# A change to a kernel

A Trainium2 kernel in raw Bass. Each change is traced through the code before it is run; then its result is given, and at the end why.

## The inputs

From the reference program:

~~~python
kernel_name = 'mk_audio_tower_d1_tok_audfeat256_r4_bad35e'
~~~

The reference program's inputs, by name, type and shape:

~~~text
x: float32 [64, 4, 256]
L0_tok_W1: float32 [64, 4]
L0_tok_b1: float32 [64]
L0_tok_W2: float32 [64, 64]
L0_tok_b2: float32 [64]
L0_tok_W3: float32 [64, 4]
L0_tok_b3: float32 [64]
L0_tok_W4: float32 [64, 64]
L0_tok_b4: float32 [64]
L0_attn_Wq: float32 [64, 64]
L0_attn_bq: float32 [64]
L0_attn_Wk: float32 [64, 64]
L0_attn_bk: float32 [64]
L0_attn_Wv: float32 [64, 64]
L0_attn_bv: float32 [64]
L0_attn_Wg: float32 [64, 192]
L0_attn_bg: float32 [192]
L0_attn_input_bias: float32 [64]
L0_attn_norm_scale: float32 [64]
L0_ffn_Wr: float32 [64, 8]
L0_ffn_br: float32 [8]
L0_ffn_W1: float32 [8, 64, 64]
L0_ffn_b1: float32 [8, 64]
L0_ffn_g1: float32 [8, 64]
L0_ffn_be1: float32 [8, 64]
L0_ffn_m1: float32 [8, 64]
L0_ffn_v1: float32 [8, 64]
L0_ffn_W2: float32 [8, 64, 64]
L0_ffn_b2: float32 [8, 64]
L0_ffn_g2: float32 [8, 64]
L0_ffn_be2: float32 [8, 64]
L0_ffn_m2: float32 [8, 64]
L0_ffn_v2: float32 [8, 64]
L0_ffn_Wo: float32 [8, 64, 64]
L0_ffn_bo: float32 [8, 64]
~~~

## The kernel

This version passes the check below. Parts that the changes do not touch are left out, as marked.

~~~python
from contextlib import ExitStack
import concourse.bass as bass
from concourse import mybir
F32 = mybir.dt.float32
ALU = mybir.AluOpType
ACT = mybir.ActivationFunctionType
AX_X = mybir.AxisListType.X
P = 128
D = 64
T = 256
NB = 64
GB = 8
SB = GB // 2
G = NB // GB
PC = SB * T
HC = PC // 2
C = 128
REF = 0.45
# ... lines 19 to 34 stand in the diff
def build(nc, x, tok_W1, tok_b1, tok_W2, tok_b2, tok_W3, tok_b3, tok_W4, tok_b4, Wq, bq, Wk, bk, Wv, bv,
          Wg, bg, input_bias, norm_scale, Wr, br, W1, b1, g1, be1, m1, v1, W2, b2, g2, be2, m2, v2, Wo, bo, out):
    with ExitStack() as ctx:
        def sb(name, shape):
            return ctx.enter_context(nc.sbuf_tensor(name, shape, F32))
        def sem(name):
            return ctx.enter_context(nc.semaphore(name))
        ident = sb("ident", [P, P])
        mean_mat = sb("mean_mat", [P, P])
        center_mat = sb("center_mat", [P, P])
# ... lines 45 to 51 stand in the diff
        fw1 = sb("fw1", [P, EP, P])
# ... lines 53 to 60 left out
        col2 = sb("col2", [P, 8])
# ... lines 62 to 65 left out
        HH = sb("HH", [P, NB // 2 * T])
# ... lines 67 to 78 stand in the diff
        LF_UT = sb("LF_UT", [P, PC])
        LI = sb("LI", [P, PC])
        NN = sb("NN", [P, PC])
        K = sb("K", [P, PC])
        H2_4 = sb("H2_4", [P, PC])
# ... lines 84 to 90 stand in the diff
        ends = sb("ends", [P, GB])
        lam = sb("lam", [P, GB])
        SQL = sb("SQL", [P, PC])
        RSL = sb("RSL", [P, PC])
        zeros = sb("zeros", [P, C])
        wide_f = sb("wide_f", [P, 2])
# ... lines 97 to 111 stand in the diff
        wb = NN[:, :].rearrange("p (t c) -> p t c", t=2)
# ... lines 113 to 119 left out
        TBALL = ctx.enter_context(nc.psum_tensor("TB", [P, 2048], F32))
# ... lines 121 to 130 stand in the diff
        def hs(h):
            return slice(HC * h, HC * h + HC)
        def tc(j):
            return slice(512 * j, 512 * j + 512)
        def rowsof(ap, c=T):
            return ap.rearrange("p (n c) -> p n c", c=c)
        def hh(a, h):
            return HH[:, bass.ds(a * PC + HC * h, HC)]
        def xn2(a, h):
            return XN2[:, bass.ds(a * PC + HC * h, HC)]
        def col(name):
            i = ROWS.index(name)
            return cols[:, i:i + 1]
# ... lines 144 to 155 stand in the diff
        mask_ready = sem("mask_ready")
        mats = sem("mats")
        setup_mm = sem("setup_mm")
        setup_out = sem("setup_out")
        derived = sem("derived")
# ... lines 161 to 166 left out
        rows_out = sem("rows_out")
# ... lines 168 to 174 stand in the diff
            "o_abs", "o_exp", "o_log", "sp_out", "ee_out", "et_out",
# ... lines 176 to 184 left out
        def after(engine, semaphore, count):
            if not isinstance(count, int) or count > 0:
                engine.wait_ge(semaphore, count)
        range_min, range_mm, range_all, wide_ready = (sem(n) for n in ("range_min", "range_mm", "range_all", "wide_ready"))
        feat_cleared, hr_cleared = sem("feat_cleared"), sem("hr_cleared")
# ... lines 190 to 192 left out
        def settle(engine, it, mix, att, late):
# ... lines 194 to 200 stand in the diff
            engine.wait_ge(wide_ready, 1)
            wide = engine.value_load(wide_i[:, :], min_val=0, max_val=1)
            with engine.If(wide != 0):
# ... lines 204 to 210 left out
                if again:
# ... lines 212 to 236 stand in the diff
                    sp.dma_start(wproj[half[h], i, :], w).then_inc(att_loaded, 16)
# ... lines 238 to 240 left out
            for dst, vs in ((v_rows, (v1, v2)), (g_rows, (g1, g2))):
                for i, v in enumerate(vs):
# ... lines 243 to 257 stand in the diff
                    sp.wait_ge(b["tr_out"], 2 * g + f + 1)
# ... lines 259 to 262 left out
            for f in range(2):
                sp.wait_ge(stored[f], 64 * G)
# ... lines 265 to 277 stand in the diff
            nc.gpsimd.memset(ones_row[:, :], 1.0).then_inc(cleared, 1)
# ... lines 279 to 300 left out
            def turn(it, att, late, plain=False):
# ... lines 302 to 310 left out
                if att:
                    pool.wait_ge(s["m_out"], SB * a + SB)
# ... lines 313 to 321 stand in the diff
                    nc.gpsimd.tensor_tensor(LI[:, :], LI[:, :], NC_[:, :], ALU.add).then_inc(s["ar_out"], 1)
# ... lines 323 to 349 left out
            def clear_feat():
# ... lines 351 to 358 stand in the diff
                after(pool, b["res"], 2 * F - 3)
# ... lines 360 to 362 left out
        def _(act):
            act.wait_ge(w_cleared, 1)
            for h in range(2):
                act.dma_start(w2_raw[half[h], D * h:D * h + D], tok_W2).then_inc(mix_loaded, 16)
# ... lines 367 to 395 stand in the diff
                        act.wait_ge(ahead["l1_mm"], 2 * (done + i) + k + 1)
# ... lines 397 to 404 left out
            def turn(it, mix, att, late, plain=False):
# ... lines 406 to 408 left out
                last_late = it == G + 1 and not plain
# ... lines 410 to 424 stand in the diff
                        nc.scalar.activation(SQL[:, hs(h)], HR[:, hs(h)], ACT.Square).then_inc(s["sqo_out"], 1)
# ... lines 426 to 432 stand in the diff
                        nc.scalar.activation(RS_FS[:, hs(h)], QB[h][:, :], ACT.Ln, bias=TOK_EPS)\
                            .then_inc(s["rs_ln"], 1)
                    for h in range(2):
                        act.wait_ge(s["rs_ln"], 2 * a + h + 1)
                        nc.scalar.activation(RS_FS[:, hs(h)], RS_FS[:, hs(h)], ACT.Exp, scale=-0.5)\
# ... lines 438 to 456 stand in the diff
                        nc.scalar.activation(LI[:, hs(h)], QB[h][:, :], ACT.Tanh, bias=bias_i, scale=0.1)\
# ... lines 458 to 472 left out
                if late:
                    for h in range(2):
                        act.wait_ge(s["rr_ln"], 2 * l + h + 1)
# ... lines 476 to 482 stand in the diff
                        nc.scalar.activation(V[:, hs(h)], QB[2 + h][:, :], ACT.Identity, bias=col("bv"))\
# ... lines 484 to 488 left out
# ... lines 489 to 502 stand in the diff
                        nc.scalar.activation(SQL[:, hs(h)], QB[2 + h][:, :], ACT.Square).then_inc(s["sq2_out"], 1)
# ... lines 504 to 511 left out
                if att:
# ... lines 513 to 518 left out
                    nc.scalar.activation(SQ[:, :], SQ[:, :], ACT.Ln, bias=1.0).then_inc(s["o_log"], 1)
# ... lines 520 to 526 stand in the diff
                        nc.scalar.activation(RSL[:, hs(h)], QB[2 + h][:, :], ACT.Ln, bias=TOK_EPS)\
# ... lines 528 to 532 left out
                if last:
# ... lines 534 to 546 stand in the diff
                        nc.scalar.activation(NN[:, hs(h)], QB[2 + h][:, :], ACT.Square).then_inc(s["den_sq"], 1)
# ... lines 548 to 553 left out
                if att:
# ... lines 555 to 567 stand in the diff
# ... lines 568 to 593 left out
        def _(pe):
            pe.wait_ge(id_ready, 2)
            for _ in range(N_WARM):
                pe.matmul(QB[0][:, 0:P], ident[:, :], ident[:, :], start=True, stop=True)
# ... lines 598 to 617 stand in the diff
# ... lines 618 to 648 left out
            def values(a, n):
# ... lines 650 to 653 left out
                for c, w in ((0, T), (1, C)):
                    for k in range(2):
                        mm = pe.matmul(QB[n][half[k], T * c:T * c + w],
# ... lines 657 to 668 stand in the diff
# ... lines 669 to 689 left out
            def turn(it, mix, att, late, plain=False):
                a, l = it - 1, it - 2
                gm, ga, gl = (it - G, a - G, l - G) if plain else (it, a, l)
                last = it == G and not plain
# ... lines 694 to 715 stand in the diff
                        pe.wait_ge(s["sq_out"], 2 * a + h + 1)
                        pe.matmul(QB[h][:, :], mean_mat[:, :], SQ[:, hs(h)], start=True, stop=True)\
# ... lines 718 to 725 stand in the diff
                        pe.matmul(QB[2 + h][:, :], mean_mat[:, :], SQL[:, hs(h)], start=True, stop=True)\
                            .then_inc(s["rms_mm"], 1)
# ... lines 728 to 746 stand in the diff
                    scores(a, (0, 1))
                    scores(a, (2, 3))
# ... lines 749 to 755 stand in the diff
                            pe.wait_ge(s["at_out"], GB * a + 3 + h)
# ... lines 757 to 762 left out
# ... lines 763 to 769 stand in the diff
# ... lines 770 to 774 left out
# ... lines 775 to 781 stand in the diff
                        pe.wait_ge(s["at_out"], GB * a + 6 + h + 1)
# ... lines 783 to 795 left out
                if att and plain:
                    for h in range(2):
                        with pe.Fori(0, D) as j:
# ... lines 799 to 801 left out
# ... lines 802 to 818 stand in the diff
# ... lines 819 to 824 left out
# ... lines 825 to 831 stand in the diff
# ... lines 832 to 887 left out
        def _(dve):
            for m, v in ((mean_mat, 1.0 / D), (sum_mat, 1.0)):
                for h in range(2):
                    nc.vector.memset(m[half[h], D * h:D * h + D], v).then_inc(mats, 1)
                    nc.vector.memset(m[half[h], D * (1 - h):D * (1 - h) + D], 0.0).then_inc(mats, 1)
# ... lines 893 to 921 stand in the diff
                    nc.vector.tensor_tensor(AT[:, SB * (bb % 2) + bb // 2, :], QB[SCORE_BANK[bb]][:, 0:3 * C], causal[:, :], ALU.mult)\
                        .then_inc(s["at_out"], 1)
            def turn(it, mix, att, late, plain=False):
                a, l = it - 1, it - 2
                gm, ga, gl = (it - G, a - G, l - G) if plain else (it, a, l)
# ... lines 927 to 942 stand in the diff
# ... lines 943 to 945 left out
                if late:
                    dve.wait_ge(s["xn2_out"], 2 * l)
                    for h in range(2):
                        dve.wait_ge(s["den_out"], l + 1)
                        dve.wait_ge(s["rms_mm"], 2 * l + h + 1)
# ... lines 951 to 957 stand in the diff
# ... lines 958 to 961 left out
                        nc.vector.tensor_scalar(K[:, hs(h)], QB[2 + h][:, :], col("bk"), 1.0 / 8.0, ALU.add,
                                                ALU.mult).then_inc(s["k_out"], 1)
                    for h in range(2):
                        dve.wait_ge(s["proj_mm"], 12 * a + 6 + h + 1)
                        nc.vector.tensor_scalar(Q[:, hs(h)], QB[h][:, :], col("bq"), None, ALU.add)\
# ... lines 967 to 970 left out
                    nc.vector.scalar_tensor_tensor(out=LF_UT[:, :], in0=LF_UT[:, :], scalar=0.0, in1=SQ[:, :],
                                                   op0=ALU.min, op1=ALU.subtract).then_inc(s["lf_out"], 1)
# ... lines 973 to 982 stand in the diff
                        nc.vector.scalar_tensor_tensor(out=hh(gl, h), in0=RSL[:, hs(h)], scalar=out_scale,
# ... lines 984 to 990 stand in the diff
# ... lines 991 to 1007 left out
                if att and plain:
# ... lines 1009 to 1015 stand in the diff
                        nc.vector.tensor_copy(xn2(gl, h), QB[2 + h][:, :]).then_inc(s["xc2_out"], 1)
# ... lines 1017 to 1023 stand in the diff
                                                   op0=ALU.max, op1=ALU.add).then_inc(s["sp_out"], 1)
# ... lines 1025 to 1031 left out
                            .then_inc(s["nn_out"], 1)
# ... lines 1033 to 1039 stand in the diff
                        dve.wait_ge(s["rs2_out"], 2 * l + h + 1)
# ... lines 1041 to 1068 left out
                if att and not plain:
                    if late:
                        dve.wait_ge(s["y_out"], 2 * l + 2)
                    for n in range(SB):
                        dve.wait_ge(s["tmp_out"], SB * a + n + 1)
                        nc.vector.scalar_tensor_tensor(out=HR3[:, n, C:T], in0=SQ[:, C * n:C * n + C],
                                                       scalar=lam[:, 2 * n + 1:2 * n + 2], in1=QB[n][:, T:T + C],
# ... lines 1076 to 1085 stand in the diff
                        if not plain:
                            dve.wait_ge(s["hr_out"], SB * a + 2 * h + 2)
                            dve.wait_ge(s["hr_a"], SB * a + 2 * h + 2)
# ... lines 1089 to 1106 stand in the diff
                nc.vector.tensor_tensor(bn_t[:, i, :], bn_cols(bn), bn_cols(mn), ALU.subtract).then_inc(bn_ready, 1)
# ... lines 1108 to 1225 left out
~~~

## The check

Each version is built for the chip and then run in the instruction-level simulator with its race detector on. The run must end, and the outputs must be finite and agree with the reference within bounds. A version can fail by a data race, a semaphore race, a deadlock, NaN or inf, wrong values, a read of memory that it has not written, or a refusal by the build. The simulator fills memory that was never written with NaN and refuses most reads of bytes that still belong to an earlier tile. The race detector takes semaphore waits and drains, with what follows from them, as order. Queue order serves between TensorE's matmuls and transposes, except in the row-tile case below; on another engine it does not order a compute instruction's write after an earlier compute instruction's read, whatever the distance. It also counts as data races, when nothing orders them, two engines on one PSUM bank and 32-partition quadrant, reads included; two matmuls from different row tiles of one tiling mode into one bank and quadrant; and two Pool instructions in which different Q7 cores both read or both write the same 16 partitions, the cores being counted from each operand's start partition. A wait on an engine's compute instruction covers its earlier compute instructions. Most reads of SBUF or PSUM bytes last written under another tensor's name are refused, padding included.

## Change 1, to the kernel above

~~~diff
--- before.py
+++ after.py
@@ -19,16 +19,16 @@
 E = 8
 LN_EXP, LN, EXP_TANH = "natural_log_exp_and_others", "natural_log", "exp_and_others"
 EP = E // 2
-UW = T + 1
+UW = T + 2
+MW = T + 1
+KA, KC = 6, 7
 FC = 512
 NFC = NB // 2 * T // FC
 TOK_EPS, RMS_EPS, BN_EPS = 1e-5, 1e-8, 1e-3
-ROWS = ["tok_b1", "tok_b2", "tok_b3", "tok_b4", "bq", "bk", "bv", "bgi", "bgf", "bgo", "input_bias", "norm_scale"]
+ROWS = ["bq", "bk", "bv", "bgi", "bgf", "bgo", "input_bias", "norm_scale"]
 BN_ROWS = ["b1", "g1", "be1", "m1", "v1", "b2", "g2", "be2", "m2", "v2"]
-NM, NV, NBN = 4, len(ROWS), len(BN_ROWS) * EP
+NV, NBN = len(ROWS), len(BN_ROWS) * EP
 SCORE_BANK = (0, 1, 2, 3, 0, 1, 0, 1)
-JS = (2, 3, 0, 1)
-JS_LAST = (2, 0, 3, 1)
 WIDEST = -140.0
 N_WARM = 14
 RMS_SCALE = 2.0 ** 40
@@ -45,7 +45,7 @@
         sum_mat = sb("sum_mat", [P, P])
         causal = sb("causal", [P, 3 * C])
         cols = sb("cols", [P, NV + NBN])
-        wac = sb("wac", [4, P])
+        w_in = sb("w_in", [P, 3 * D])
         w2T = sb("w2T", [P, P])
         w4T = sb("w4T", [P, D])
         wproj = sb("wproj", [P, 6, D])
@@ -67,12 +67,11 @@
         XN2 = sb("XN2", [P, NB // 2 * T])
         feat = sb("feat", [P, T])
         decay_ends = sb("decay_ends", [P, G * GB])
-        X = sb("X", [4, GB * T])
-        A = sb("A", [P, GB * T])
-        CT = sb("CT", [P, PC])
-        Z = sb("Z", [P, GB * T])
+        X = sb("X", [P, 2, 512])
         U = sb("U", [P, GB * UW])
-        UF = sb("UF", [P, GB * UW])
+        E1 = sb("E1", [P, 2048])
+        E2 = sb("E2", [P, 2048])
+        E3 = sb("E3", [P, 1024])
         SQ = sb("SQ", [P, PC])
         XC_IS = sb("XC_IS", [P, PC])
         RS_FS = sb("RS_FS", [P, PC])
@@ -84,7 +83,7 @@
         Q = sb("Q", [P, PC])
         V = sb("V", [P, PC])
         EO = sb("EO", [P, PC])
-        M = sb("M", [P, SB * UW])
+        M = sb("M", [P, SB * MW])
         NC_ = sb("NC_", [P, PC])
         HR = sb("HR", [P, PC])
         AT = sb("AT", [P, GB, 3 * C])
@@ -97,15 +96,16 @@
         wide_i = ctx.enter_context(nc.sbuf_tensor("wide_i", [1, 1], mybir.dt.int32))
         sel = RSL[:, HC:HC + P]
         vk, m_row, mq = SQL[:, 0:HC], SQL[:, HC:PC], RSL[:, 0:HC]
-        mix_rows = SQL[0:NM, 0:P]
-        att_rows = SQL[0:NV - NM, 2 * P:3 * P]
+        att_rows = SQL[0:NV, 2 * P:3 * P]
         bn_rows = SQL[0:NBN, P:2 * P]
         w2_raw = RSL[:, 0:P]
         w4_raw = RSL[0:D, P:2 * P]
+        in_raw = SQL[0:D, 3 * P:3 * P + 2 * KC].rearrange("o (t r) -> o t r", r=KC)
+        in_rep = SQL[0:D, 4 * P:6 * P].rearrange("o (t i r) -> o t i r", t=2, r=32)
         g_rows, v_rows = XN2[:, 6 * PC:7 * PC], XN2[:, 7 * PC:8 * PC]
-        H1 = [A[:, 0:1024].rearrange("p (s c) -> p s c", s=2), A[:, 1024:2048].rearrange("p (s c) -> p s c", s=2)]
-        H2 = [Z[:, 0:1024].rearrange("p (s c) -> p s c", s=2), Z[:, 1024:2048].rearrange("p (s c) -> p s c", s=2)]
-        H2_AHEAD = [CT[:, :], Z[:, 1024:2048], U[:, 0:1024], K[:, :], H2_4[:, :], RS_FS[:, :], Z[:, 0:1024]]
+        H1 = [E1[:, 0:1024].rearrange("p (s c) -> p s c", s=2), E1[:, 1024:2048].rearrange("p (s c) -> p s c", s=2)]
+        H2 = [E2[:, 0:1024].rearrange("p (s c) -> p s c", s=2), E2[:, 1024:2048].rearrange("p (s c) -> p s c", s=2)]
+        H2_AHEAD = [E3[:, :], E2[:, 1024:2048], U[:, 0:1024], K[:, :], H2_4[:, :], RS_FS[:, :], E2[:, 0:1024]]
         H2_AHEAD = [v.rearrange("p (s c) -> p s c", s=2) for v in H2_AHEAD]
         WM = [AT[:, 0:4, 0:T], AT[:, 4:8, 0:T]]
         BOW = LF_UT[:, 0:T]
@@ -121,10 +121,7 @@
         TB = [TBALL[:, 512 * j:512 * j + 512] for j in range(4)]
         QB = [ctx.enter_context(nc.psum_tensor(f"QB{j}", [P, 512], F32)) for j in range(4)]
         U3 = U[:, :].rearrange("p (n c) -> p n c", c=UW)
-        UF3 = UF[:, :].rearrange("p (n c) -> p n c", c=UW)
-        A3 = A[:, :].rearrange("p (n c) -> p n c", c=T)
-        Z3 = Z[:, :].rearrange("p (n c) -> p n c", c=T)
-        M3 = M[:, :].rearrange("p (n c) -> p n c", c=UW)
+        M3 = M[:, :].rearrange("p (n c) -> p n c", c=MW)
         NC3 = NC_[:, :].rearrange("p (n c) -> p n c", c=C)
         HR3 = HR[:, :].rearrange("p (n c) -> p n c", c=T)
         half = [slice(0, D), slice(D, P)]
@@ -144,12 +141,16 @@
         def bn_cols(name):
             i = NV + BN_ROWS.index(name) * EP
             return cols[:, i:i + EP]
-        neg_bf, bias_i, neg_bo, a_bias, c_bias, out_scale = (col2[:, i:i + 1] for i in range(6))
+        neg_bf, bias_i, neg_bo, out_scale = (col2[:, i:i + 1] for i in range(4))
         mix_loaded = sem("mix_loaded")
         bn_loaded = sem("bn_loaded")
         att_loaded = sem("att_loaded")
         ffn_loaded = sem("ffn_loaded")
-        x_in = sem("x_in")
+        x_in = [sem("x_in0"), sem("x_in1")]
+        x_again = sem("x_again")
+        x_ones = sem("x_ones")
+        in_cleared = sem("in_cleared")
+        in_copied = sem("in_copied")
         w_cleared = sem("w_cleared")
         cleared = sem("cleared")
         id_ready = sem("id_ready")
@@ -168,7 +169,7 @@
         t2_ready = sem("t2_ready")
         folded = sem("folded")
         s = {n: sem(n) for n in (
-            "ac_mm", "a_out", "c_out", "u0_out", "mix_relu", "mix_mm", "mix_add", "uf_out", "fin_mm", "fin_add", "h1_out",
+            "mix_mm", "relu_a", "relu_v", "fin_first", "fin_mm", "h1_a", "h1_v",
             "lnc_mm", "sq_out", "xc_out", "var_mm", "rs_ln", "rs_out", "xn_out",
             "proj_mm", "f_out", "i_out", "k_out", "q_out", "v_out", "o_out",
             "f_abs", "f_exp", "f_log", "lf_out", "li_out", "m_out", "t1_out", "lf2_out", "lg_out",
@@ -194,7 +195,8 @@
             if mix:
                 engine.wait_ge(s["feat_out"], SB * it)
             if att:
-                engine.wait_ge(s["h1_out"], 2 * it)
+                engine.wait_ge(s["h1_a"], it)
+                engine.wait_ge(s["h1_v"], it)
             if late:
                 engine.wait_ge(s["o_h"], 2 * it - 2)
         def plain_pass(engine, turn, prepare=None, again=None):
@@ -212,25 +214,27 @@
                     for i in range(N_AHEAD + 1):
                         again(i, N_AHEAD)
         N_AHEAD = 2 * EP - 1
-        N_MIX, N_ATT, N_FFN, N_BN = NM + 5, 18, 13, len(BN_ROWS)
+        N_MIX, N_ATT, N_FFN, N_BN = 10, 18, 13, len(BN_ROWS)
         def load_rows(engine, name, v):
             i, n = ROWS.index(name), 3 if v is bg else 1
-            dst, loaded = (mix_rows[i:i + n, :], mix_loaded) if i < NM else (att_rows[i - NM:i - NM + n, :], att_loaded)
-            engine.dma_start(dst.rearrange("a (t d) -> a t d", t=2),
+            engine.dma_start(att_rows[i:i + n, :].rearrange("a (t d) -> a t d", t=2),
                              v.rearrange("(a t d) -> a t d", a=n, t=1).to_broadcast([n, 2, D]))\
-                .then_inc(loaded, 16)
+                .then_inc(att_loaded, 16)
         block = ctx.enter_context(nc.Block())
         @block.sync
         def _(sp):
-            def load_x(g):
-                return sp.dma_start(X[:, :].rearrange("d (b l) -> d b l", l=T),
-                                    x[bass.ds(g * GB, GB)].rearrange("b d l -> d b l"))
-            with nc.allow_non_contiguous_dma(reason="weights of 64 x 4"):
-                sp.dma_start(wac[:, 0:D], tok_W1.rearrange("o d -> d o")).then_inc(mix_loaded, 16)
-                sp.dma_start(wac[:, D:P], tok_W3.rearrange("o d -> d o")).then_inc(mix_loaded, 16)
-            for n, v in (("tok_b1", tok_b1), ("tok_b2", tok_b2), ("tok_b3", tok_b3), ("tok_b4", tok_b4)):
-                load_rows(sp, n, v)
-            load_x(0).then_inc(x_in, 16)
+            def load_x(g, buf, loaded):
+                for j in range(4):
+                    sp.dma_start(X[32 * j:32 * j + 4, buf, :].rearrange("d (b l) -> d b l", l=T),
+                                 x[bass.ds(g * GB + 2 * j, 2)].rearrange("b d l -> d b l")).then_inc(loaded, 16)
+            with nc.allow_non_contiguous_dma(reason="biases as columns"):
+                sp.dma_start(in_raw[:, 0, 0:4], tok_W1).then_inc(mix_loaded, 16)
+                sp.dma_start(in_raw[:, 1, 0:4], tok_W3).then_inc(mix_loaded, 16)
+                for t, r, v in ((0, 4, tok_b1), (0, 5, tok_b2), (1, 4, tok_b3), (1, 5, tok_b4), (1, 6, tok_b4)):
+                    sp.dma_start(in_raw[:, t, r:r + 1], v.rearrange("(o a) -> o a", a=1)).then_inc(mix_loaded, 16)
+            sp.wait_ge(x_ones, 1)
+            load_x(0, 0, x_in[0])
+            load_x(1, 1, x_in[1])
             sp.wait_ge(mix_loaded, 16 * N_MIX)
             for i, w in enumerate((Wg[:, D:2 * D], Wg[:, 0:D], Wk, Wq, Wv, Wg[:, 2 * D:3 * D])):
                 for h in range(2):
@@ -243,15 +247,15 @@
                     sp.dma_start(dst[:, 512 * i:512 * i + 512],
                                  v.rearrange("(a e) h -> a (e h)", a=1).to_broadcast([P, E * D]))\
                         .then_inc(rows_loaded, 16)
-            with sp.Fori(1, G) as g:
-                sp.wait_ge(s["ac_mm"], 4 * g)
-                load_x(g).then_inc(x_in, 16)
+            for g in range(2, G):
+                sp.wait_ge(s["fin_mm"], 2 * g - 2)
+                load_x(g, g % 2, x_in[g % 2])
             sp.wait_ge(wide_ready, 1)
             wide = sp.value_load(wide_i[:, :], min_val=0, max_val=1)
             with sp.If(wide != 0):
                 with sp.Fori(0, G) as g:
-                    sp.wait_ge(s["ac_mm"], 4 * (g + G))
-                    load_x(g).then_inc(x_in, 16)
+                    sp.wait_ge(s["fin_mm"], 2 * (g + G))
+                    load_x(g, 0, x_again)
             ov = out.rearrange("(g s f n) (b i) (e j) -> g s e f i n b j", g=G, s=2, f=2, n=2, i=32, e=2)
             with sp.Fori(0, G) as g:
                 for f in range(2):
@@ -265,13 +269,15 @@
         @block.gpsimd
         def _(pool):
             nc.gpsimd.memset(w2_raw[:, :], 0.0).then_inc(w_cleared, 1)
+            nc.gpsimd.memset(X[:, :, :], 1.0).then_inc(x_ones, 1)
+            nc.gpsimd.memset(in_rep, 0.0).then_inc(in_cleared, 1)
             nc.gpsimd.memset(ident[:, :], 0.0).then_inc(id_ready, 1)
             pool.wait_ge(id_ready, 1)
             nc.gpsimd.affine_select(out=ident[:, :], in_=ident[:, :], compare_op=ALU.not_equal, fill=1.0, base=0,
                                     pattern=[[-1, P]], channel_multiplier=1).then_inc(id_ready, 1)
             nc.gpsimd.memset(fw2[:, :, :], 0.0).then_inc(w_cleared, 1)
-            nc.gpsimd.memset(U3[:, :, 0:1], 0.0).then_inc(cleared, 1)
-            nc.gpsimd.memset(UF[:, :], 0.0).then_inc(cleared, 1)
+            for c in (0, UW - 1):
+                nc.gpsimd.memset(U3[:, :, c:c + 1], 0.0).then_inc(cleared, 1)
             nc.gpsimd.memset(M3[:, :, 0:1], 0.0).then_inc(cleared, 1)
             nc.gpsimd.memset(feat[:, :], 0.0).then_inc(cleared, 1)
             nc.gpsimd.memset(zeros[:, :], 0.0).then_inc(cleared, 1)
@@ -313,9 +319,9 @@
                     nc.gpsimd.tensor_tensor(rowsof(LF_UT[:, :]), rowsof(LF_UT[:, :]), M3[:, :, 0:T], ALU.add)\
                         .then_inc(s["t1_out"], 1)
                     pool.wait_ge(s["t1_out"], a + 1)
-                    nc.gpsimd.tensor_tensor(rowsof(LF_UT[:, :]), rowsof(LF_UT[:, :]), M3[:, :, 1:UW], ALU.subtract)\
+                    nc.gpsimd.tensor_tensor(rowsof(LF_UT[:, :]), rowsof(LF_UT[:, :]), M3[:, :, 1:MW], ALU.subtract)\
                         .then_inc(s["lf2_out"], 1)
-                    nc.gpsimd.tensor_tensor(rowsof(LI[:, :]), rowsof(LI[:, :]), M3[:, :, 1:UW], ALU.subtract)\
+                    nc.gpsimd.tensor_tensor(rowsof(LI[:, :]), rowsof(LI[:, :]), M3[:, :, 1:MW], ALU.subtract)\
                         .then_inc(s["lg_out"], 1)
                     pool.wait_ge(s["is_out"], a + 1)
                     pool.wait_ge(s["nd_out"], a + 1)
@@ -351,8 +357,9 @@
                 pool.wait_ge(s["feat_out"], SB * G)
                 pool.wait_ge(ahead["h2"], 2 * N_AHEAD)
                 nc.gpsimd.memset(feat[:, :], 0.0).then_inc(feat_cleared, 1)
-                nc.gpsimd.memset(U3[:, :, 0:1], 0.0).then_inc(feat_cleared, 1)
-                pool.wait_ge(feat_cleared, 2)
+                for c in (0, UW - 1):
+                    nc.gpsimd.memset(U3[:, :, c:c + 1], 0.0).then_inc(feat_cleared, 1)
+                pool.wait_ge(feat_cleared, 3)
             plain_pass(pool, plain_turn, clear_feat)
             pool.wait_ge(b["bo_out"], 1)
             for F in range(2 * G):
@@ -367,29 +374,12 @@
             act.dma_start(w4_raw.rearrange("o (t d) -> o t d", t=2),
                           tok_W4.rearrange("o (t d) -> o t d", t=1).to_broadcast([D, 2, D])).then_inc(mix_loaded, 16)
             nc.scalar.preload_act_table_set(LN_EXP)
-            act.wait_ge(derived, 2)
-            def inputs(it, js):
-                for i in js:
-                    j = JS[i]
-                    act.wait_ge(s["ac_mm"], 4 * it + i + 1)
-                    nc.scalar.activation(A3[half[0], 2 * j:2 * j + 2, :], rowsof(TB[j][half[0], :]), ACT.Identity,
-                                         bias=a_bias[half[0], :]).then_inc(s["a_out"], 1)
-                    nc.scalar.activation(A3[half[1], 2 * j:2 * j + 2, ::-1], rowsof(TB[j][half[0], :]), ACT.Identity,
-                                         bias=a_bias[half[0], :]).then_inc(s["a_out"], 1)
-            def relu(it, k, js):
-                for i in js:
-                    j = JS[i]
-                    act.wait_ge(s["mix_add"], 28 * it + 4 * k + i + 1)
-                    nc.scalar.activation(U3[:, 2 * j:2 * j + 2, 1:UW], Z3[:, 2 * j:2 * j + 2, :], ACT.Relu)\
-                        .then_inc(s["mix_relu"], 1)
-            def last_relu(it, js):
-                for i in js:
-                    j = JS_LAST[i]
-                    act.wait_ge(s["mix_add"], 28 * it + 24 + i + 1)
-                    nc.scalar.activation(UF3[half[0], 2 * j:2 * j + 2, 1:T], Z3[half[0], 2 * j:2 * j + 2, 0:T - 1],
-                                         ACT.Relu).then_inc(s["uf_out"], 1)
-                    nc.scalar.activation(UF3[half[1], 2 * j:2 * j + 2, 0:T - 1],
-                                         Z3[half[1], 2 * j:2 * j + 2, T - 2::-1], ACT.Relu).then_inc(s["uf_out"], 1)
+            act.wait_ge(cleared, 6)
+            def relu(it, k):
+                for j in (0, 2):
+                    act.wait_ge(s["mix_mm"], 32 * it + 4 * k + j + 1)
+                    nc.scalar.activation(U3[:, 2 * j:2 * j + 2, 1:T + 1], rowsof(TB[j][:, :]), ACT.Relu)\
+                        .then_inc(s["relu_a"], 1)
             def ahead_step(i, done=0):
                 if i < N_AHEAD:
                     for k in range(2):
@@ -410,15 +400,16 @@
                 if plain:
                     settle(act, it, mix, att, late)
                 if mix:
-                    inputs(it, (0, 1))
-                if att:
+                    after(act, s["fin_mm"], 2 * it)
+                    relu(it, 0)
+                if att:
+                    if not plain:
+                        after(act, s["hr_a"], SB * a)
                     for h in range(2):
                         act.wait_ge(s["lnc_mm"], 2 * a + h + 1)
                         nc.scalar.activation(SQ[:, hs(h)], QB[h][:, :], ACT.Square).then_inc(s["sq_out"], 1)
                 if last:
                     ahead_step(0)
-                if mix:
-                    inputs(it, (2, 3))
                 if late:
                     for h in range(2):
                         act.wait_ge(s["o_h"], 2 * l + h + 1)
@@ -426,7 +417,7 @@
                 if last_late:
                     ahead_step(5)
                 if mix:
-                    relu(it, 0, (0, 1))
+                    relu(it, 1)
                 if att:
                     for h in range(2):
                         act.wait_ge(s["var_mm"], 2 * a + h + 1)
@@ -438,19 +429,15 @@
                             .then_inc(s["rs_out"], 1)
                 if last:
                     ahead_step(1)
-                if mix:
-                    relu(it, 0, (2, 3))
                 if att:
                     nc.scalar.preload_act_table_set(EXP_TANH)
                 if mix:
-                    relu(it, 1, (0, 1))
+                    relu(it, 2)
                 if att:
                     for h in range(2):
                         act.wait_ge(s["proj_mm"], 12 * a + h + 1)
                         nc.scalar.activation(LF_UT[:, hs(h)], QB[2 + h][:, :], ACT.Identity, bias=neg_bf, scale=-1.0)\
                             .then_inc(s["f_out"], 1)
-                if mix:
-                    relu(it, 1, (2, 3))
                 if att:
                     for h in range(2):
                         act.wait_ge(s["proj_mm"], 12 * a + 2 + h + 1)
@@ -476,7 +463,7 @@
                         nc.scalar.activation(RSL[:, hs(h)], RSL[:, hs(h)], ACT.Exp, scale=-0.5)\
                             .then_inc(s["rr_out"], 1)
                 if mix:
-                    relu(it, 2, range(4))
+                    relu(it, 3)
                 if att:
                     for h in range(2):
                         act.wait_ge(s["proj_mm"], 12 * a + 8 + h + 1)
@@ -489,14 +476,14 @@
                 if last:
                     ahead_step(2)
                 if mix:
-                    relu(it, 3, range(4))
+                    relu(it, 4)
                 if att:
                     act.wait_ge(s["lf2_out"], a + 1)
                     nc.scalar.activation(RS_FS[:, :], LF_UT[:, :], ACT.Exp).then_inc(s["fs_out"], 1)
                     act.wait_ge(s["lg_out"], a + 1)
                     nc.scalar.activation(XC_IS[:, :], LI[:, :], ACT.Exp).then_inc(s["is_out"], 1)
                 if mix:
-                    relu(it, 4, range(4))
+                    relu(it, 5)
                 if late:
                     for h in range(2):
                         act.wait_ge(s["l2c_mm"], 2 * l + h + 1)
@@ -520,7 +507,7 @@
                 if last:
                     ahead_step(3)
                 if mix:
-                    relu(it, 5, range(4))
+                    relu(it, 6)
                 if late:
                     for h in range(2):
                         act.wait_ge(s["var2_mm"], 2 * l + h + 1)
@@ -534,13 +521,11 @@
                     act.wait_ge(s["ik_out"], G)
                     ahead_step(4)
                 if mix:
-                    last_relu(it, (0, 1))
+                    relu(it, 7)
                 if att and not plain:
                     for h in range(2):
                         act.wait_ge(s["ut_mm"], 2 * a + h + 1)
                         nc.scalar.activation(LF_UT[:, hs(h)], QB[h][:, :], ACT.Identity).then_inc(s["ut_out"], 1)
-                if mix:
-                    last_relu(it, (2, 3))
                 if att:
                     for h in range(2):
                         act.wait_ge(s["den_mm"], 2 * a + h + 1)
@@ -555,13 +540,12 @@
                     act.wait_ge(s["ee_out"], a + 1)
                     nc.scalar.activation(EO[:, :], EO[:, :], ACT.Exp, scale=-1.0).then_inc(s["et_out"], 1)
                 if mix:
-                    for h in range(2):
-                        act.wait_ge(s["fin_add"], 2 * it + h + 1)
-                        nc.scalar.activation(hh(gm, h), Z[:, hs(h)], ACT.Relu, bias=c_bias).then_inc(s["h1_out"], 1)
+                    act.wait_ge(s["fin_mm"], 2 * it + 1)
+                    nc.scalar.activation(hh(gm, 0), TB[0][:, :], ACT.Relu).then_inc(s["h1_a"], 1)
             turn(0, True, False, False)
-            act.wait_ge(derived, 6)
+            act.wait_ge(derived, 4)
             turn(1, True, True, False)
-            act.wait_ge(setup_out, 5)
+            act.wait_ge(setup_out, 7)
             for i, n in enumerate(("v1", "v2")):
                 nc.scalar.activation(bn_s[:, i, :], bn_cols(n), ACT.Ln, bias=BN_EPS).then_inc(bn_ln, 1)
             act.wait_ge(bn_ln, 2)
@@ -598,20 +582,31 @@
             pe.wait_ge(mix_loaded, 16 * N_MIX)
             pe.transpose(TB[0][:, 0:P], w2_raw, ident[:, :]).then_inc(setup_mm, 1)
             pe.transpose(TB[1][:, 0:D], w4_raw, ident[0:D, 0:D]).then_inc(setup_mm, 1)
-            pe.transpose(TB[2][:, 0:NM], mix_rows, ident[0:NM, 0:NM]).then_inc(setup_mm, 1)
-            pe.wait_ge(setup_out, 3)
+            pe.wait_ge(in_copied, 2)
+            for t in range(2):
+                pe.transpose(TB[2][:, D * t:D * t + D], in_rep[:, t].rearrange("o i r -> o (i r)"),
+                             ident[0:D, 0:D]).then_inc(setup_mm, 1)
+            pe.wait_ge(setup_out, 5)
             pe.wait_ge(cleared, 6)
-            def inputs(it, js):
-                for j in js:
-                    pe.matmul(TB[j][:, :], wac[:, :], X[:, tc(j)], start=True, stop=True).then_inc(s["ac_mm"], 1)
-            def layer(it, k, js):
-                for j in js:
+            def inputs(it, k, buf):
+                for j in range(4):
+                    if k > 0:
+                        pe.wait_ge(s["relu_v" if j % 2 else "relu_a"], 16 * it + 2 * (k - 1) + j // 2 + 1)
+                    elif j < 2:
+                        after(pe, s["h1_v" if j else "h1_a"], it)
+                    mm = pe.matmul(TB[j][:, :], w_in[32 * j:32 * j + KA, 0:P], X[32 * j:32 * j + KA, buf, :],
+                                   start=True, stop=(k == 0))
                     if k == 0:
-                        pe.wait_ge(s["u0_out"], 4 * it + JS.index(j) + 1)
-                    else:
-                        pe.wait_ge(s["mix_relu"], 24 * it + 4 * (k - 1) + JS.index(j) + 1)
-                    pe.matmul(TB[j][:, :], w2T[:, :], U3[:, 2 * j:2 * j + 2, 0:T], start=True, stop=True)\
-                        .then_inc(s["mix_mm"], 1)
+                        mm.then_inc(s["mix_mm"], 1)
+            def layer(it, k, buf):
+                inputs(it, k, buf)
+                for j0 in (0, 2):
+                    for j in (j0, j0 + 1):
+                        for r in range(2):
+                            down = r ^ (j % 2 * (k - 1) % 2)
+                            mm = pe.matmul(TB[j][half[r ^ (j % 2)], :], w2T[half[r], D * r:D * r + D],
+                                           U3[half[r], 2 * j:2 * j + 2, 2 * down:2 * down + T], start=False, stop=True)
+                        mm.then_inc(s["mix_mm"], 1)
             def project(a, l, p, late):
                 freed = (None, "rs_ln", "f_out", "i_out", "k_out", "q_out")[p]
                 for h in range(2):
@@ -657,12 +652,25 @@
                                        LF_UT[:, C * (2 * n + c) + D * k:C * (2 * n + c) + D * k + D],
                                        AT[:, SB * k + n, T * c:T * c + w], start=True, stop=True)
                 mm.then_inc(s["av_mm"], 1)
-            def final(it, h):
-                pe.wait_ge(s["uf_out"], 8 * it + 4 * h + 4)
-                for k in range(2):
-                    n = SB * k + 2 * h
-                    mm = pe.matmul(TB[h][half[k], :], w4T[:, :], UF3[:, n:n + 2, 0:T], start=True, stop=True)
-                mm.then_inc(s["fin_mm"], 1)
+            def final(it, buf):
+                def half_sum(a, start):
+                    for j in (0, 2, 3, 1):
+                        down = a ^ (j // 2)
+                        r = down ^ (j % 2)
+                        if start:
+                            pe.wait_ge(s["relu_v" if j % 2 else "relu_a"], 16 * it + 14 + j // 2 + 1)
+                        mm = pe.matmul(TB[j % 2][half[j // 2], :], w4T[half[r], :],
+                                       U3[half[r], 2 * j:2 * j + 2, 2 * down:2 * down + T], start=start, stop=not start)
+                        if start:
+                            mm.then_inc(s["fin_first"], 1)
+                        elif j in (2, 1):
+                            mm.then_inc(s["fin_mm"], 1)
+                half_sum(0, True)
+                for j in range(4):
+                    pe.matmul(TB[j % 2][half[j // 2], :], w_in[32 * j:32 * j + KC, P:P + D], X[32 * j:32 * j + KC, buf, :],
+                              start=False, stop=False)
+                pe.wait_ge(s["fin_first"], 4 * it + 4)
+                half_sum(1, False)
             def experts_in(t, banks, done):
                 F = t // EP
                 for i in range(2):
@@ -694,22 +702,23 @@
                 last_late = it == G + 1 and not plain
                 if plain:
                     settle(pe, it, mix, att, late)
-                if mix:
-                    pe.wait_ge(x_in, 16 * it + 16)
-                    after(pe, s["mix_add"], 28 * it)
-                    inputs(it, JS[0:2])
+                buf = 0 if plain else it % 2
+                if mix:
+                    if plain:
+                        pe.wait_ge(x_again, 64 * gm + 64)
+                    else:
+                        pe.wait_ge(x_in[buf], 64 * (it // 2) + 64)
+                    inputs(it, 0, buf)
                 if att:
                     for h in range(2):
                         if not plain:
                             after(pe, s["hr_out"], SB * a - SB + h + 1)
-                        pe.wait_ge(s["h1_out"], 2 * a + h + 1)
+                        pe.wait_ge(s["h1_v" if h else "h1_a"], a + 1)
                         center(QB[h], h, hh(ga, h), s["lnc_mm"])
                 if last:
                     ahead_step(0)
                 if mix:
-                    after(pe, s["fin_add"], 2 * it)
-                    inputs(it, JS[2:4])
-                    layer(it, 0, JS[0:2])
+                    layer(it, 1, buf)
                 if att:
                     for h in range(2):
                         pe.wait_ge(s["xc_out"], 2 * a + h + 1)
@@ -718,8 +727,6 @@
                             .then_inc(s["var_mm"], 1)
                 if last_late:
                     ahead_step(5)
-                if mix:
-                    layer(it, 0, JS[2:4])
                 if late:
                     for h in range(2):
                         pe.wait_ge(s["sqo_out"], 2 * l + h + 1)
@@ -728,19 +735,19 @@
                 if last:
                     ahead_step(1)
                 if mix:
-                    layer(it, 1, JS)
+                    layer(it, 2, buf)
                 if att:
                     for p in range(4):
                         project(a, l, p, late)
                 if mix:
-                    layer(it, 2, JS)
+                    layer(it, 3, buf)
                 if att:
                     for p in range(4, 6):
                         project(a, l, p, late)
                 if last:
                     ahead_step(2)
                 if mix:
-                    layer(it, 3, JS)
+                    layer(it, 4, buf)
                 if att and not plain:
                     pe.wait_ge(s["k_out"], 2 * a + 2)
                     pe.wait_ge(s["q_out"], 2 * a + 2)
@@ -749,7 +756,7 @@
                 if last_late:
                     ahead_step(6)
                 if mix:
-                    layer(it, 4, JS)
+                    layer(it, 5, buf)
                 if late:
                     for h in range(2):
                         if att:
@@ -763,7 +770,7 @@
                 if last:
                     ahead_step(3)
                 if mix:
-                    layer(it, 5, JS)
+                    layer(it, 6, buf)
                 if att and not plain:
                     scores(a, (6, 7))
                 if late:
@@ -775,7 +782,7 @@
                 if last:
                     ahead_step(4)
                 if mix:
-                    layer(it, 6, JS_LAST)
+                    layer(it, 7, buf)
                 if att and not plain:
                     for h in range(2):
                         pe.wait_ge(s["u_out"], 2 * a + h + 1)
@@ -802,17 +809,17 @@
                             pe.wait_ge(rec, J * REC + 2)
                             pe.matmul(QB[0][:, :], sel, K[:, hs(h)], start=True, stop=True)
                             pe.matmul(QB[1][:, :], sel, Q[:, hs(h)], start=True, stop=True).then_inc(bcast_mm, 1)
-                for n in range(SB):
-                    if att and not plain:
+                if mix:
+                    final(it, buf)
+                if att and not plain:
+                    for n in range(SB):
                         values(a, n)
-                    if mix and n % 2 == 1:
-                        final(it, n // 2)
             turn(0, True, False, False)
             pe.wait_ge(att_loaded, 16 * N_ATT)
-            pe.transpose(QB[2][:, 0:NV - NM], att_rows, ident[0:NV - NM, 0:NV - NM]).then_inc(setup_mm, 1)
+            pe.transpose(QB[2][:, 0:NV], att_rows, ident[0:NV, 0:NV]).then_inc(setup_mm, 1)
             pe.wait_ge(bn_loaded, 16 * N_BN)
             pe.transpose(QB[3][:, 0:NBN], bn_rows, ident[0:NBN, 0:NBN]).then_inc(setup_mm, 1)
-            pe.wait_ge(setup_out, 5)
+            pe.wait_ge(setup_out, 7)
             pe.wait_ge(mats, 9)
             turn(1, True, True, False)
             turn(2, True, True, True)
@@ -825,7 +832,7 @@
             pe.transpose(QB[0][0:1, 0:P], wide_f[:, 0:1], ident[:, :]).then_inc(range_mm, 1)
             ahead_step(7)
             def wait_cleared():
-                pe.wait_ge(feat_cleared, 2)
+                pe.wait_ge(feat_cleared, 3)
             plain_pass(pe, turn, wait_cleared, ahead_step)
             pe.wait_ge(s["feat_out"], SB * G)
             pe.wait_ge(bn_ready, 8)
@@ -893,29 +900,23 @@
             dve.wait_ge(mats, 8)
             dve.wait_ge(id_ready, 2)
             nc.vector.tensor_tensor(center_mat[:, :], ident[:, :], mean_mat[:, :], ALU.subtract).then_inc(mats, 1)
-            for i, (dst, src) in enumerate(((w2T[:, :], TB[0][:, 0:P]), (w4T[:, :], TB[1][:, 0:D]),
-                                            (cols[:, 0:NM], TB[2][:, 0:NM]))):
-                dve.wait_ge(setup_mm, i + 1)
+            dve.wait_ge(mix_loaded, 16 * N_MIX)
+            dve.wait_ge(in_cleared, 1)
+            for t, n in enumerate((KA, KC)):
+                nc.vector.tensor_copy(in_rep[:, t, :, 0:n], in_raw[:, t:t + 1, 0:n].to_broadcast([D, 4, n]))\
+                    .then_inc(in_copied, 1)
+            for i, (dst, src, n) in enumerate(((w2T[:, :], TB[0][:, 0:P], 1), (w4T[:, :], TB[1][:, 0:D], 2),
+                                               (w_in[:, 0:D], TB[2][:, 0:D], 4), (w_in[:, D:P], TB[2][:, 0:D], 4),
+                                               (w_in[:, P:P + D], TB[2][:, D:P], 4))):
+                dve.wait_ge(setup_mm, n)
                 nc.vector.tensor_copy(dst, src).then_inc(setup_out, 1)
-            dve.wait_ge(setup_out, 3)
-            nc.vector.tensor_tensor(a_bias, col("tok_b1"), col("tok_b2"), ALU.add).then_inc(derived, 1)
-            nc.vector.scalar_tensor_tensor(out=c_bias, in0=col("tok_b4"), scalar=2.0, in1=col("tok_b3"),
-                                           op0=ALU.mult, op1=ALU.add).then_inc(derived, 1)
             dve.wait_ge(cleared, 6)
             dve.wait_ge(mask_ready, 3)
-            def add(it, k, js):
-                for i, j in enumerate(js):
-                    dve.wait_ge(s["mix_mm"], 28 * it + 4 * k + i + 1)
-                    nc.vector.tensor_tensor(Z[:, tc(j)], TB[j][:, :], A[:, tc(j)], ALU.add).then_inc(s["mix_add"], 1)
-            def start(it, js):
-                for i in js:
-                    j = JS[i]
-                    dve.wait_ge(s["ac_mm"], 4 * it + i + 1)
-                    nc.vector.tensor_copy(CT[half[j // 2], 512 * (j % 2):512 * (j % 2) + 512], TB[j][half[1], :])\
-                        .then_inc(s["c_out"], 1)
-                    dve.wait_ge(s["a_out"], 8 * it + 2 * i + 2)
-                    nc.vector.tensor_scalar(U3[:, 2 * j:2 * j + 2, 1:UW], A3[:, 2 * j:2 * j + 2, :], 0.0, None,
-                                            ALU.max).then_inc(s["u0_out"], 1)
+            def relu(it, k):
+                for j in (1, 3):
+                    dve.wait_ge(s["mix_mm"], 32 * it + 4 * k + j + 1)
+                    nc.vector.tensor_scalar(U3[:, 2 * j:2 * j + 2, 1:T + 1], rowsof(TB[j][:, :]), 0.0, None, ALU.max)\
+                        .then_inc(s["relu_v"], 1)
             def scores(a, bs):
                 for bb in bs:
                     dve.wait_ge(s["at_mm"], GB * a + bb + 1)
@@ -927,16 +928,15 @@
                 if plain:
                     settle(dve, it, mix, att, late)
                 if mix:
-                    dve.wait_ge(s["fin_add"], 2 * it)
-                    start(it, (0, 1))
+                    after(dve, s["fin_mm"], 2 * it)
+                    relu(it, 0)
                 if att:
                     dve.wait_ge(s["nn_out"], SB * a)
                     for h in range(2):
                         dve.wait_ge(s["sq_out"], 2 * a + h + 1)
                         nc.vector.tensor_copy(XC_IS[:, hs(h)], QB[h][:, :]).then_inc(s["xc_out"], 1)
                 if mix:
-                    start(it, (2, 3))
-                    add(it, 0, JS)
+                    relu(it, 1)
                 if att:
                     for h in range(2):
                         dve.wait_ge(s["xc_out"], 2 * a + h + 1)
@@ -951,7 +951,7 @@
                         nc.vector.tensor_tensor(RSL[:, hs(h)], QB[2 + h][:, :], NN[:, hs(h)], ALU.add)\
                             .then_inc(s["rms_add"], 1)
                 if mix:
-                    add(it, 1, JS)
+                    relu(it, 2)
                 if att:
                     if late:
                         dve.wait_ge(s["ik_out"], a)
@@ -973,10 +973,10 @@
                     dve.wait_ge(s["lf_out"], a + 1)
                     dve.wait_ge(s["li_out"], a + 1)
                     for n in range(SB):
-                        nc.vector.tensor_tensor_scan(M3[:, n, 1:UW], LF_UT[:, T * n:T * n + T], LI[:, T * n:T * n + T],
+                        nc.vector.tensor_tensor_scan(M3[:, n, 1:MW], LF_UT[:, T * n:T * n + T], LI[:, T * n:T * n + T],
                                                      0.0, ALU.add, ALU.max).then_inc(s["m_out"], 1)
                 if mix:
-                    add(it, 2, JS)
+                    relu(it, 3)
                 if late:
                     for h in range(2):
                         dve.wait_ge(s["y_out"], 2 * l + h + 1)
@@ -984,7 +984,7 @@
                                                        in1=hh(gl, h), op0=ALU.mult, op1=ALU.add)\
                             .then_inc(s["h2_out"], 1)
                 if mix:
-                    add(it, 3, JS)
+                    relu(it, 4)
                 if att and not plain:
                     scores(a, range(0, 4))
                     dve.wait_ge(s["lf2_out"], a + 1)
@@ -1009,7 +1009,7 @@
                     nc.vector.memset(NC_[:, :], 0.0).then_inc(s["nd_out"], 1)
                     nc.vector.memset(HR[:, :], 0.0).then_inc(hr_cleared, 1)
                 if mix:
-                    add(it, 4, JS)
+                    relu(it, 5)
                 if late:
                     for h in range(2):
                         dve.wait_ge(s["sq2_out"], 2 * l + h + 1)
@@ -1017,7 +1017,7 @@
                 if att and not plain:
                     scores(a, range(4, 6))
                 if mix:
-                    add(it, 5, JS)
+                    relu(it, 6)
                 if att:
                     dve.wait_ge(s["o_log"], a + 1)
                     nc.vector.scalar_tensor_tensor(out=EO[:, :], in0=EO[:, :], scalar=0.0, in1=SQ[:, :],
@@ -1033,7 +1033,7 @@
                 if att and not plain:
                     scores(a, range(6, 8))
                 if mix:
-                    add(it, 6, JS_LAST)
+                    relu(it, 7)
                 if late:
                     for h in range(2):
                         dve.wait_ge(s["xc2_out"], 2 * l + h + 1)
@@ -1076,10 +1076,8 @@
                                                        op0=ALU.mult, op1=ALU.add).then_inc(s["hr_a"], 1)
                         nc.vector.tensor_copy(HR3[:, n, 0:C], QB[n][:, 0:C]).then_inc(s["hr_out"], 1)
                 if mix:
-                    for h in range(2):
-                        dve.wait_ge(s["fin_mm"], 2 * it + h + 1)
-                        nc.vector.tensor_tensor(Z[:, hs(h)], TB[h][:, :], CT[:, hs(h)], ALU.add)\
-                            .then_inc(s["fin_add"], 1)
+                    dve.wait_ge(s["fin_mm"], 2 * it + 2)
+                    nc.vector.tensor_scalar(hh(gm, 1), TB[1][:, :], 0.0, None, ALU.max).then_inc(s["h1_v"], 1)
                 if att:
                     dve.wait_ge(s["et_out"], a + 1)
                     for h in range(2):
@@ -1089,18 +1087,18 @@
                         nc.vector.tensor_tensor(HR[:, hs(h)], HR[:, hs(h)], EO[:, hs(h)], ALU.mult)\
                             .then_inc(s["o_h"], 1)
             turn(0, True, False, False)
-            dve.wait_ge(setup_mm, 4)
-            nc.vector.tensor_copy(cols[:, NM:NV], QB[2][:, 0:NV - NM]).then_inc(setup_out, 1)
             dve.wait_ge(setup_mm, 5)
+            nc.vector.tensor_copy(cols[:, 0:NV], QB[2][:, 0:NV]).then_inc(setup_out, 1)
+            dve.wait_ge(setup_mm, 6)
             nc.vector.tensor_copy(cols[:, NV:NV + NBN], QB[3][:, 0:NBN]).then_inc(setup_out, 1)
-            dve.wait_ge(setup_out, 4)
+            dve.wait_ge(setup_out, 6)
             nc.vector.tensor_scalar(neg_bf, col("bgf"), -1.0, None, ALU.mult).then_inc(derived, 1)
             nc.vector.tensor_scalar(bias_i, col("bgi"), col("input_bias"), 0.1, ALU.add, ALU.mult).then_inc(derived, 1)
             nc.vector.tensor_scalar(neg_bo, col("bgo"), -1.0, None, ALU.mult).then_inc(derived, 1)
             nc.vector.tensor_scalar(out_scale, col("norm_scale"), RMS_SCALE ** 0.5, None, ALU.mult)\
                 .then_inc(derived, 1)
             turn(1, True, True, False)
-            dve.wait_ge(setup_out, 5)
+            dve.wait_ge(setup_out, 7)
             dve.wait_ge(bn_rs, 1)
             for i, (gn, bn, mn) in enumerate((("g1", "b1", "m1"), ("g2", "b2", "m2"))):
                 nc.vector.tensor_tensor(bn_s[:, i, :], bn_s[:, i, :], bn_cols(gn), ALU.mult).then_inc(bn_ready, 1)
~~~

### Trace

1. Hunks in order.
- Constants: UW becomes T+2, MW = T+1, KA = 6, KC = 7; ROWS falls to 8, NM and JS go.
- Buffers: w_in [P,192], X [P,2,512], E1/E2/E3 replace A, Z, CT; UF goes; in_raw and in_rep are views of SQL.
- Semaphores: x_in pair, x_again, x_ones, in_cleared, in_copied, relu_a, relu_v, fin_first, h1_a, h1_v.
- SP: column loads, double-buffered X. Pool: new memsets.
- ACT and DVE: relu straight from TB banks, j even on ACT, j odd on DVE; ACT gains an `hr_a` wait.
- PE: input matmuls accumulate into TB, 64x64 layers, `final` ahead of `values`.
- Setup counts shift.

2. Setup bytes. att_rows is SQL columns 256–383 on 8 rows, bn_rows 128–255 on 40, in_raw 384–397, in_rep 512–767. All are disjoint inside 1024. in_raw[:,0,6] is never written; is it read? The copy takes `0:n` with n = KA = 6 for t = 0, and for t = 1 seven columns, all loaded (W3, b3, b4, b4). in_rep is zeroed under `in_cleared` before DVE copies, and PE waits `in_copied` 2. No unwritten byte is read.

3. Setup counts. mix_loaded: W1, W3, five biases, two w2, one w4 = 10 = N_MIX. att_loaded: 12 wproj + bq, bk, bv, bg, input_bias, norm_scale = 18. setup_mm: 1, 2, 3, 4, then 5 and 6; DVE waits 1, 2, 4, 4, 4, then 5, 6. setup_out reaches 5, then 6, 7, matching PE 5, DVE 6 and 7, ACT 7. cleared: two U columns, M, feat, zeros, ones_row = 6. derived now totals 4, and ACT waits 4. feat_cleared totals 3.

4. Weights and ones. The transpose puts row r of replica i at partition 32i+r. X is set to 1.0, then SP waits `x_ones` and overwrites rows 32j..32j+3. Six rows give W1·x + b1 + b2; seven give W3·x + b3 + 2·b4, the old a_bias and c_bias.

5. X buffers. Turn 0 waits x_in[0] ≥ 64, turn 1 x_in[1] ≥ 64, turn 2 x_in[0] ≥ 128. Load g = 2 waits fin_mm ≥ 2, so final(0) has read buffer 0; g = 7 waits 12, the end of turn 5. The refill's increments come only after PE passed the earlier wait, so the counts cannot mix. In the plain pass load g waits 2(g+G), and PE waits x_again 64·gm+64.

6. Layer counts. mix_mm per turn: 4 from `inputs(it,0)` plus 7·4 = 32. relu waits 32·it+4k+j+1, so k = 7, j = 3 gives 32·it+32. relu_a and relu_v make 2 per k, 16 per turn; PE at k waits 16·it+2(k-1)+j//2+1. relu k overwrites U after layer k's j block has read it. Within a turn this closes.

7. Direction. k = 1: down = r, outputs swap halves for odd j. k = 2: down = r^1 for odd j, which matches the swapped contents. After seven swaps direction d of odd j lies in half d^1; `r = down ^ (j % 2)` agrees. Offset 0 reads t-1, offset 2 reads t+1, with columns 0 and 257 zero. Old `UF3` gave the same two shifts. Output j goes to TB[j%2], half j//2, the old n = 4k+2h.

8. PSUM bits and row tiles. `inputs` with start at k = 0, and at every later k, clears and writes all four quadrants of TB[j]; layers add. Do different row tiles meet in one bank and quadrant? In a layer r = 0 and r = 1 write opposite halves. The 6-row input matmul uses a 32-row tile and the layer a 64-row one, so they are not of one tiling mode. In `final`, half_sum(0) puts j = 0 from r = 0 into TB[0] half 0, and half_sum(1) puts j = 0 from r = 1 there: different row tiles, same mode. Between them stands `pe.wait_ge(s["fin_first"], 4 * it + 4)`, which orders them.

9. Final's readers. The order is 0, 2, 3, 1, so fin_mm's first increment follows both halves of TB[0] and the second both of TB[1]. ACT reads TB[0] at 2·it+1, DVE TB[1] at 2·it+2. The next turn writes TB[0] and TB[1] after h1_a and h1_v ≥ it; TB[2] and TB[3] were released by final's relu waits of 16·it+16. U is rewritten only after fin_mm ≥ 2·it.

10. Removed waits. The old h1_out followed fin_add, hence DVE's HR work. Now h1_a does not. Could ACT's Square overwrite SQ while DVE still reads it for HR3? `after(act, s["hr_a"], SB * a)` precedes it: a = 1 waits 4, the whole previous group. QB[0] is held by the hr_out wait; QB[2] and QB[3] are released because PE waits h1_v, which DVE issues after its HR reads. EO, RS_FS and LF_UT are rewritten by ACT after the o_h wait of the late part. In turn G, where no mix work runs, the old code had none of that turn's mix waits either, so DVE's own fin_add wait was not what kept its buffers there.

11. Progress. Old layer k became k+1 in the same places, except that the second half of old layer 0, which stood after the variance matmuls, moved up to the first half's place. Layer 1 needs relu 0 of both engines; DVE's relu 0 precedes its XC copy, and PE's variance matmuls follow layer 1. `final` needs relu 7, which ACT issues before ut_out and DVE before its HR work; `values` then follows. No cycle appears.

12. Plain and ahead. H2_AHEAD's U view covers zero columns, and Pool clears both again before the plain pass. ACT's h1_a wait covers only part of final's U reads, but `ahead["l1_mm"]` comes from later PE work. SBUF shrinks. Some ahead and settle lines are left out, so their waits are not judged.

13. Weighing: no printed line gives a fault. The riskiest new access is half_sum(1) on banks just written from the other row tile, closed by the fin_first wait; next is SQ, closed by hr_a. The forecast is a pass, with residual risk in race rules over the mixed tile shapes.

Verdict before the run: it passes the check (chance of passing: 77 in 100).

### Result

The version passed the check.

## Why change 1 passed

A near version failed with a semaphore race:

~~~text
SemaphoreRace: PE (I-3396) waits for semaphore $104 x_in >= 64, which can be met by SP (I-60) (incremented it to 16), SP (I-61) (incremented it to 32), SP (I-62) (incremented it to 48), SP (I-63) (incremented it to 64) and also by SP (I-64) (incremented it to 80), SP (I-65) (incremented it to 96), SP (I-66) (incremented it to 112), SP (I-67) (incremented it to 128): on hardware the wait may pass after either.
~~~

From that version to this one (the hunks that bear on the fault; 4 others are left out):

~~~diff
--- before.py
+++ after.py
@@ -147,5 +147,6 @@
         att_loaded = sem("att_loaded")
         ffn_loaded = sem("ffn_loaded")
-        x_in = sem("x_in")
+        x_in = [sem("x_in0"), sem("x_in1")]
+        x_again = sem("x_again")
         x_ones = sem("x_ones")
         in_cleared = sem("in_cleared")
@@ -223,8 +224,8 @@
         @block.sync
         def _(sp):
-            def load_x(g, buf):
+            def load_x(g, buf, loaded):
                 for j in range(4):
                     sp.dma_start(X[32 * j:32 * j + 4, buf, :].rearrange("d (b l) -> d b l", l=T),
-                                 x[bass.ds(g * GB + 2 * j, 2)].rearrange("b d l -> d b l")).then_inc(x_in, 16)
+                                 x[bass.ds(g * GB + 2 * j, 2)].rearrange("b d l -> d b l")).then_inc(loaded, 16)
             with nc.allow_non_contiguous_dma(reason="biases as columns"):
                 sp.dma_start(in_raw[:, 0, 0:4], tok_W1).then_inc(mix_loaded, 16)
@@ -233,6 +234,6 @@
                     sp.dma_start(in_raw[:, t, r:r + 1], v.rearrange("(o a) -> o a", a=1)).then_inc(mix_loaded, 16)
             sp.wait_ge(x_ones, 1)
-            load_x(0, 0)
-            load_x(1, 1)
+            load_x(0, 0, x_in[0])
+            load_x(1, 1, x_in[1])
             sp.wait_ge(mix_loaded, 16 * N_MIX)
             for i, w in enumerate((Wg[:, D:2 * D], Wg[:, 0:D], Wk, Wq, Wv, Wg[:, 2 * D:3 * D])):
@@ -249,5 +250,5 @@
             for g in range(2, G):
                 sp.wait_ge(s["fin_mm"], 2 * g - 2)
-                load_x(g, g % 2)
+                load_x(g, g % 2, x_in[g % 2])
             sp.wait_ge(wide_ready, 1)
             wide = sp.value_load(wide_i[:, :], min_val=0, max_val=1)
@@ -255,5 +256,5 @@
                 with sp.Fori(0, G) as g:
                     sp.wait_ge(s["fin_mm"], 2 * (g + G))
-                    load_x(g, 0)
+                    load_x(g, 0, x_again)
             ov = out.rearrange("(g s f n) (b i) (e j) -> g s e f i n b j", g=G, s=2, f=2, n=2, i=32, e=2)
             with sp.Fori(0, G) as g:
@@ -699,5 +705,8 @@
                 buf = 0 if plain else it % 2
                 if mix:
-                    pe.wait_ge(x_in, 64 * it + 64)
+                    if plain:
+                        pe.wait_ge(x_again, 64 * gm + 64)
+                    else:
+                        pe.wait_ge(x_in[buf], 64 * (it // 2) + 64)
                     inputs(it, 0, buf)
                 if att:
~~~

The near version broke at the double-buffered X. SP issues `load_x(0, 0, x_in[0])` and `load_x(1, 1, x_in[1])` back to back, eight DMAs with nothing between.

In the near version all eight raised one `x_in`, and PE waited `64 * it + 64`. The message shows the result: PE's wait for 64 can be met by SP (I-60) to (I-63), reaching 64, and also by (I-64) to (I-67), reaching 128.

The deciding rule is in the message, and the Trainium skill's DMA page agrees. Completion is not FIFO per issuing engine, and two DMAs in flight on one semaphore can fill each other's count, so each in-flight slot that is waited for separately needs its own semaphore.

Here `x_in = [sem("x_in0"), sem("x_in1")]` gives each buffer its own count, and PE waits `x_in[buf]` for `64 * (it // 2) + 64`. Turn 0's wait can be met only by buffer 0's first four DMAs, 4·16 = 64.

The refill of a buffer waits `fin_mm` at `2 * g - 2`. For g = 2 that is 2, which follows turn 0's X reads and so PE's earlier wait, and the two counts on `x_in[0]` cannot mix. The plain pass has `x_again`, and each load after its first waits for the preceding plain turn's `fin_mm`.

On a chip. No chip run of this version is shown, and a pass in the simulator leaves that open.

The trace in hindsight. The forecast was right. Step 5 decided the semaphore question: 64 for turn 0, 128 on `x_in[0]` for turn 2, and a refill only after `fin_mm` 2. Recounted, these hold, as does g = 7 waiting 12. Step 13 named `half_sum(1)` and SQ as riskiest instead of the X semaphores; their lines do order those accesses, but no run shows either line missing on its own. Step 3's 18 attention loads rest partly on left-out lines, and step 12 leaves the ahead and settle lines unjudged. Step 8's tile sizes for the 6-row matmuls were inferred. The pass settles the residual doubt over mixed tile shapes for the checker only.

To carry over. When a load becomes double-buffered, check that DMAs which can be in flight together for different buffers, and are waited for separately, do not raise one semaphore, and that a buffer's refill is issued only after the consumer has passed its earlier wait.
